# A change to a kernel

A Trainium2 kernel in raw Bass for eight cores. Each change is traced through the code before it is run; then its result is given, and at the end why.

## The inputs

From the reference program:

~~~python
kernel_name = 'mk_adaln_d1_jaxref_r4_85a4fd'
_drawn_inputs = setup_inputs
def setup_inputs(seed: int=0):
    np.random.seed(seed)
    _w = jnp.asarray
    def _L0_attn_setup():
        import jax, jax.numpy as jnp
        import numpy as np
        B, SQ, H = (2, 512, 512)
        NH = 16
        HN = H // NH
        key = jax.random.key(seed)
        ks = jax.random.split(key, 6)
        query = jax.random.normal(ks[0], (B, SQ, H), dtype=jnp.float32)
        k_in = jax.random.normal(ks[1], (B, SQ, H), dtype=jnp.float32)
        v_in = jax.random.normal(ks[2], (B, SQ, H), dtype=jnp.float32)
        Wqkv = jax.random.normal(ks[3], (3 * H, H), dtype=jnp.float32) * (1.0 / np.sqrt(H))
        Wproj = jax.random.normal(ks[4], (H, H), dtype=jnp.float32) * (1.0 / np.sqrt(H))
        bproj = jnp.zeros((H,), dtype=jnp.float32)
        return {'query': query, 'key': k_in, 'value': v_in, 'Wqkv': Wqkv, 'Wproj': Wproj, 'bproj': bproj}
    _L0_attn_in = _L0_attn_setup()
    def _L0_ffn_setup():
        import jax, jax.numpy as jnp
        import numpy as np
        DIM = 512
        HID = 1408
        ZERO_POINT = 128.0
        def _qlinear(x, wq, scale):
            W = (wq.astype(jnp.float32) - ZERO_POINT) * scale[:, None]
            return jnp.einsum('bsd,hd->bsh', x, W)
        key = jax.random.key(seed)
        ks = jax.random.split(key, 7)
        B, S = (4, 512)
        sg = jax.random.uniform(ks[1], (HID,)) * (0.02 / np.sqrt(DIM)) + 0.0001
        su = jax.random.uniform(ks[3], (HID,)) * (0.02 / np.sqrt(DIM)) + 0.0001
        sd = jax.random.uniform(ks[5], (DIM,)) * (0.02 / np.sqrt(HID)) + 0.0001
        return {'x': jax.random.normal(ks[0], (B, S, DIM), dtype=jnp.float32), 'wq_gate': jax.random.randint(ks[2], (HID, DIM), 0, 64, dtype=jnp.int32), 's_gate': sg, 'wq_up': jax.random.randint(ks[4], (HID, DIM), 0, 64, dtype=jnp.int32), 's_up': su, 'wq_down': jax.random.randint(ks[6], (DIM, HID), 0, 64, dtype=jnp.int32), 's_down': sd}
    _L0_ffn_in = _L0_ffn_setup()
    _L0_c = _w((lambda *s: np.random.randn(*s).astype(np.float32) * 0.05)(2, 512))
    _L0_wmod = _w((lambda *s: np.random.randn(*s).astype(np.float32) * 0.05)(512, 6 * 512) * 512 ** (-0.5))
    _d = {'L0_attn_query': _L0_attn_in['query'], 'L0_attn_key': _L0_attn_in['key'], 'L0_attn_value': _L0_attn_in['value'], 'L0_attn_Wqkv': _L0_attn_in['Wqkv'], 'L0_attn_Wproj': _L0_attn_in['Wproj'], 'L0_attn_bproj': _L0_attn_in['bproj'], 'L0_ffn_wq_gate': _L0_ffn_in['wq_gate'], 'L0_ffn_s_gate': _L0_ffn_in['s_gate'], 'L0_ffn_wq_up': _L0_ffn_in['wq_up'], 'L0_ffn_s_up': _L0_ffn_in['s_up'], 'L0_ffn_wq_down': _L0_ffn_in['wq_down'], 'L0_ffn_s_down': _L0_ffn_in['s_down'], 'L0_c': _L0_c, 'L0_wmod': _L0_wmod}
    _x0 = _d['L0_attn_query']
    _d['L0_attn_query'] = jax.random.normal(jax.random.fold_in(jax.random.key(seed), 1), (2, 1024, 512), dtype=_x0.dtype)
    del _x0
    return _d
def setup_inputs(seed=0):
    import zlib
    import numpy as np
    out = dict(_drawn_inputs(seed))
    spreads = {'L0_attn_bproj': (0.0, 0.334)}
    factors = {'L0_attn_Wqkv': 3.369,
     'L0_attn_Wproj': 3.366,
     'L0_ffn_s_gate': 8.0,
     'L0_ffn_s_up': 8.0,
     'L0_ffn_s_down': 8.0}
    for name, (base, spread) in spreads.items():
        noise = np.random.default_rng([zlib.crc32(name.encode()), seed]).standard_normal(out[name].shape)
        drawn = base * np.exp(spread * noise) if base else spread * noise
        out[name] = jnp.asarray(drawn.astype(out[name].dtype))
    for name, factor in factors.items():
        out[name] = (out[name] * factor).astype(out[name].dtype)
    return out
~~~

## The kernel

This version passes the check below. Parts that the changes do not touch are left out, as marked.

~~~python
import numpy as np
import concourse.bass as bass
import concourse.mybir as mybir
from concourse.bass_utils import run_bass_kernel_spmd
FP32 = mybir.dt.float32
FP32R = mybir.dt.float32r
INT32 = mybir.dt.int32
UINT32 = mybir.dt.uint32
ALU = mybir.AluOpType
ACT = mybir.ActivationFunctionType
AX = mybir.AxisListType
CORES = 8
P = 128
B, SEQ, D = 2, 1024, 512
NTOK = B * SEQ
NH, HD = 16, 32
QUARTERS = CORES // B
OWN = SEQ // QUARTERS
OT = OWN // P
KT = D // P
CH_HEADS = NH // B
HG = P // HD
NHG = CH_HEADS // HG
NG = B * NHG
KV = CH_HEADS * HD
HID = 1408
HT = HID // P
BANK = 512
CH = BANK
NCH = NTOK // CH
CT = CH // P
NKT = SEQ // P
NMOD = 6
CA, SA, GA, GB, CB, SB = range(NMOD)
MOD_COLUMNS = (1, 0, 2, 5, 4, 3)
EPS = 1e-5
GATE_FLOOR = 0.25
ZERO_POINT = 128.0
EXACT_R = 2048.0
NORM = float(np.float32(1.0) / np.sqrt(np.float32(HD)))
USES = [("P", 0, CA), ("S", 0, CA), ("P", 0, SA), ("S", 0, SA), ("K", 0, 0), ("K", 0, 1), ("Q", 0, 0), ("V", 0, 0), ("V", 0, 1),
        ("K", 1, 0), ("K", 1, 1), ("V", 1, 0), ("P", 1, GA), ("V", 1, 1), ("P", 1, GB),
        ("K", 2, 0), ("K", 2, 1), ("Q", 2, 0), ("V", 2, 0), ("V", 2, 1), ("S", 2, GA), ("S", 2, GB),
        ("K", 3, 0), ("K", 3, 1), ("V", 3, 0), ("P", 3, CB), ("V", 3, 1), ("P", 3, SB)]
USE_AT = {use: n for n, use in enumerate(USES)}
STAGED = [use for use in USES if use[0] in "KQ"]
K_ROWS, Q_ROWS = (0, 0, 1), (0, 1, 0)
STACK = len(K_ROWS) * HD
MROWS = HG * OT
FULL = STACK + MROWS
ROUNDS = HG * OT * 2
UNITS = NG * NKT
PAIRS = UNITS // 2
PSLOTS = 4
PROJ_AT = {3 * NKT: 0, 3 * NKT + 2: 1}
LOW_ORDER = (2, 0, 3, 1)
CLOCK_STEPS = 6
PIECES = 8
PIECES_IN = {u: 1 for u in (*range(1, NKT + 4), *range(NKT + 6, 2 * NKT + 3), 3 * NKT - 2)} | {3 * NKT - 1: 2, 3 * NKT: 2, 3 * NKT + 1: 2, 3 * NKT + 2: 1}
assert sum(PIECES_IN.values()) == 3 * PIECES
ROUND_ORDER = [(g, h, qt, half) for b in range(B) for half in range(2)
               for g in range(b * NHG, (b + 1) * NHG) for h in range(HG) for qt in range(OT)]
FIRST_ROUND = {ch: ch * NHG * HG * OT for ch in range(NCH)}
LAST_ROUND = {g: max(n for n, r in enumerate(ROUND_ORDER) if r[0] == g) for g in range(NG)}
ROUNDS_IN = {("V", 1, 0): 5, ("P", 1, GA): 1, ("V", 1, 1): 5, ("P", 1, GB): 1, ("K", 2, 0): 2, ("K", 2, 1): 2,
             ("Q", 2, 0): 3, ("V", 2, 0): 5, ("V", 2, 1): 5, ("S", 2, GA): 1, ("S", 2, GB): 1, ("K", 3, 0): 1,
             ("K", 3, 1): 2, ("V", 3, 0): 6, ("P", 3, CB): 2, ("V", 3, 1): 6, ("P", 3, SB): 2}
TURN_X = (("V", 0, 0), ("V", 1, 0), ("K", 2, 1))
SECOND_SPLIT = (("V", 0, 0), ("V", 1, 0), ("Q", 2, 0))
VECTOR_SPLIT = 2
VECTOR_HIGH = 1
STATS_AT = (None, ("V", 0, 0), ("V", 1, 0))
NORM_AT = (("K", 1, 0), ("V", 1, 1))
FIRST_TURN = ("K", 3, 0)
TURN_AT = NKT // 2
INVERT_AT = (NKT, 5, 5, 3)
HIGH_AT = {2 * NKT - 1: 0, 3 * NKT - 1: 1, 4 * NKT - 2: 2}
LOW_AT = {2 * NKT: 0, 3 * NKT: 1, 4 * NKT - 1: 2}
WP_HI_AT = {1: NG - 1}
WP_LO_AT = {2: NG - 1}
STEP_ROUNDS = (2, 0, 2, 0, 2, 0, 0, 0) + (2, 0, 2, 0, 0, 0, 0, 0) + (2, 0, 2, 0, 0, 0, 0, 0)
assert sum(ROUNDS_IN.values()) + sum(STEP_ROUNDS) == NG * ROUNDS
def build(nc, x, cT, wmod, wq, wk, wv, wproj, bproj, wg, sg, wu, su, wd, sd, out):
    base = (nc.sbuf_base + 31) // 32 * 32
    mark = [base]
    def place(name, shape, dtype, at=None):
        size = 4 * int(np.prod(shape[1:]))
        where = mark[0] if at is None else at
        t = nc.alloc_sbuf_tensor_at(name, shape, dtype, offset=where)
        if at is None:
            mark[0] = where + (size + 31) // 32 * 32
        return t, where
    ident, _ = place("ident", [P, P], FP32)
    ones, _ = place("ones", [P, HD], FP32)
    quarter, _ = place("quarter", [P, HD], FP32)
# ... lines 96 to 100 left out
    modcol, _ = place("modcol", [P, NMOD, KT, B], FP32)
# ... lines 102 to 118 left out
        t, at = place(f"k_stack{b}", [P, NHG, HG, SEQ], FP32R)
        k_stack.append(t), at_kst.append(at)
        t, at = place(f"q_stack{b}", [P, NHG, HG, OWN], FP32R)
# ... lines 122 to 130 left out
        t, at = place(f"hT_lo{slot}", [P, KT, CH], FP32R)
        hT_lo.append(t)
        hT_full.append(place(f"hT_full{slot}", [P, KT, CH], FP32, at=at)[0])
        for part in parts:
# ... lines 135 to 169 left out
    xs, _ = place("xs", [P, 2, KT, OWN], FP32R, at=at_kst[1] + 8 * HT * OWN)
# ... lines 171 to 173 left out
    x2full, _ = place("x2full", [P, KT, OWN], FP32, at=at_v + 16 * OWN)
    xn2, _ = place("xn2", [P, OT, D], FP32, at=at_wmod)
    yy, _ = place("yy", [P, OT, D], FP32, at=at_wmod + 4 * OT * D)
    S = nc.alloc_psum_tensor("S", [P, HG, BANK], FP32)
    M = nc.alloc_psum_tensor("M", [P, 2, BANK], FP32)
    A = nc.alloc_psum_tensor("A", [P, 2, BANK], FP32)
    def sem(name):
        return nc.alloc_semaphore(name)
# ... lines 182 to 210 left out
    x1_ready, var2_ready, rstd2_ready, xn2_ready, x2T_ready, x2_hi, x2_full, x2_lo, x2_hi_late, x2_full_late, x2_lo_late = (sem(n) for n in (
        "x1_ready", "var2_ready", "rstd2_ready", "xn2_ready", "x2T_ready", "x2_hi", "x2_full", "x2_lo", "x2_hi_late", "x2_full_late", "x2_lo_late"))
# ... lines 213 to 215 left out
    def wait(eng, semaphore, value):
        if value > 0:
            eng.wait_ge(semaphore, value)
    KINDS = ("K", "Q", "V")
    COPIED_ROW = 16 * HG
    def wait_keys(eng, ch):
        eng.wait_ge(k_restacked[ch], 2 * COPIED_ROW)
        eng.wait_ge(k_copied[ch], COPIED_ROW)
    def wait_queries(eng, b):
        eng.wait_ge(q_restacked[b], COPIED_ROW)
        eng.wait_ge(q_copied[b], 2 * COPIED_ROW)
    def staging(use):
        kind, _, i = use
        return q_stage if kind == "Q" else stage[:, i, :, :]
    def restack_keys(eng, ch, rows, copied=k_restacked):
        wait_evacuated(eng, ("K", ch, NHG - 1))
        at = ch % (NCH // B) * CH
        for row in rows:
            for h in range(HG):
                to = k_stack[ch // (NCH // B)][HD * row:HD * (row + 1), :, h, at:at + CH]
                of = stage[HD * h:HD * (h + 1), :, K_ROWS[row], :]
                eng.dma_start(to.bitcast(FP32), of.bitcast(FP32)).then_inc(copied[ch], 16)
    def restack_queries(eng, b, rows, copied=q_restacked):
        wait_evacuated(eng, ("Q", b * (NCH // B), 0))
        for row in rows:
            for h in range(HG):
                to = q_stack[b][HD * row:HD * (row + 1), :, h, :]
                of = q_stage[HD * h:HD * (h + 1), Q_ROWS[row], :].rearrange("d (g t) -> d g t", g=NHG)
                eng.dma_start(to.bitcast(FP32), of.bitcast(FP32)).then_inc(copied[b], 16)
    def rounds_in(use):
        first = sum(ROUNDS_IN.get(u, 0) for u in USES[:USE_AT[use]])
        return range(first, first + ROUNDS_IN.get(use, 0))
    TURNED = rounds_in(FIRST_TURN).stop
    assert LAST_ROUND[0] < TURNED
    def rounds_of(u):
        first = sum(ROUNDS_IN.values()) + sum(STEP_ROUNDS[:u])
        return range(first, first + sum(STEP_ROUNDS[u:u + 1]))
    def sums_to(j):
        return sum(not direct(before) for before in range(j + 1))
    def direct(j):
        return j == PAIRS - 1
    def pieces_of(u):
        first = sum(PIECES_IN.get(before, 0) for before in range(u))
        return range(first, first + PIECES_IN.get(u, 0))
    def uses_of(ch):
        return [use for use in USES if use[1] == ch]
    def wait_evacuated(eng, use):
        n = USE_AT[use]
        eng.wait_ge(bank_free[n % 2], n // 2 + 1)
    def by_width(eng, program, wide_weights, weights):
        eng.wait_ge(wide_ready, 1)
        is_wide = eng.value_load(wide[0:1, 0:1])
        with eng.If(is_wide == 0):
            program(weights)
        with eng.Else():
            program(wide_weights)
    def if_wide(eng, program):
        eng.wait_ge(wide_ready, 1)
        is_wide = eng.value_load(wide[0:1, 0:1])
        with eng.If(is_wide != 0):
            program()
    columns_done, columns_ready = sem("columns_done"), sem("columns_ready")
    def ctx_home(g):
        return A[:, g % 2, 0:OWN]
    def turned_x2(kt):
        return S[:, kt // 2, kt % 2 * OWN:(kt % 2 + 1) * OWN]
    def turned_m(g):
        return S[0:FULL, 0, 0:P] if g == 0 else M[0:FULL, 0, 0:P]
    def max_columns(g):
        at = MROWS * (g % 2 == 0)
        return slice(at, at + FULL)
    def gate_bank(ht):
        return A[:, 0, 0:OWN] if ht == 0 else S[:, ht % 2 * 2, 0:OWN]
    def up_bank(ht):
        return A[:, 1, 0:OWN] if ht == 0 else S[:, ht % 2 * 2 + 1, 0:OWN]
    block = nc.Block()
    block.__enter__()
    @block.sync
    def _(sp):
        def load_x(ch):
            wait(sp, xT_ready, (ch - 1) * KT)
            sp.dma_start(xin[:, ch % 2, :, :], x[ch]).then_inc(x_loaded[ch % 2], 16)
        def load_mod(n):
            wait(sp, use_done, USE_AT[next(use for use in USES if use[0] == "P" and use[2] == n - 2)] + 1 if n >= 2 else 0)
            sp.dma_start(wmod_sb[:, n % 2, :, :], wmod[n]).then_inc(wmod_loaded[n % 2], 16)
        def load_w(part):
            sp.dma_start(w_raw[:, part, :, :], (wk, wq, wv)[part]).then_inc(w_loaded[part], 16)
# ... lines 303 to 334 left out
        def reload_weights():
            sp.wait_ge(conv_ready, 3 * PIECES)
            for j, w in enumerate((wg, wu, wd)):
                sp.dma_start(ffn_raw[j][:, :], w).then_inc(ffn_loaded[j], 16)
        if_wide(sp, reload_weights)
        for half in range(2):
            columns = slice(half * D // 2, (half + 1) * D // 2)
            sp.wait_ge(y_ready[0], half + 1)
            sp.dma_start(out[0:P, columns], yy[:, 0, columns]).then_inc(stored, 16)
        sp.wait_ge(stored, 16 * 2 * OT)
    @block.tensor
    def _(pe):
        def mod_partial(n, bank):
            for kt in range(KT):
                rows = slice(HD * kt, HD * (kt + 1))
                mm = pe.matmul(bank[rows, :], cond[:, kt, :], wmod_sb[:, n % 2, kt, :], start=True, stop=True, tile_position=(0, HD * kt))
            return mm
        def mod_sum(n, bank):
            if n in (GA, GB):
                return pe.matmul(bank, own_row[:, :], partial[:, n % 2, :], start=True, stop=True)
            for jt in range(KT):
                mm = pe.matmul(bank[:, jt * B:(jt + 1) * B], partial[:, n % 2, jt * P:(jt + 1) * P], quarter[:, 0:B], start=True, stop=True)
            return mm
        def turn_x(ch, tiles):
            pe.wait_ge(xn_ready, ch + 1)
            for kt in tiles:
                wait(pe, hT_full_ready, (ch - 1) * KT + kt + 1)
                if ch > VECTOR_HIGH:
                    pe.wait_ge(hT_hi_ready, (ch - 1) * KT + kt + 1)
                for i in range(CT):
                    mm = pe.transpose(S[:, kt, i * P:(i + 1) * P], xin[:, ch % 2, i, kt * P:(kt + 1) * P], ident[:, :])
                mm.then_inc(xT_ready, 1)
        def three(target, left, right, kt, first, last):
            (left_hi, left_lo), (right_hi, right_lo) = left, right
            pe.matmul(target, left_lo, right_hi, start=first, stop=False)
            pe.matmul(target, left_hi, right_lo, start=False, stop=False)
            return pe.matmul(target, left_hi, right_hi, start=False, stop=last)
        def keys_high(n, tiles, rounds):
            _, ch, i = USES[n]
            for kt in tiles:
                pe.wait_ge(hT_hi_ready, ch * KT + kt + 1)
                for w in (w_hi, w_lo):
                    pe.matmul(A[:, n % 2, :], w[0][:, kt, i * P:(i + 1) * P], hT_hi[ch % 2][:, kt, :], start=(kt == 0 and w is w_hi), stop=False)
                key_rounds(rounds, kt)
        def key_rounds(rounds, step):
            for left in rounds[step * len(rounds) // (2 * KT):(step + 1) * len(rounds) // (2 * KT)]:
                max_scores(left)
        def keys_low(n, rounds):
            _, ch, i = USES[n]
            for kt in range(KT):
                pe.wait_ge(hT_lo_ready, ch * KT + kt + 1)
                mm = pe.matmul(A[:, n % 2, :], w_hi[0][:, kt, i * P:(i + 1) * P], hT_lo[ch % 2][:, kt, :], start=False, stop=(kt == KT - 1))
                if kt == KT - 1:
                    mm.then_inc(use_done, 1)
                key_rounds(rounds, KT + kt)
        def project(n):
# ... lines 391 to 397 left out
            elif kind == "S":
                wait_evacuated(pe, next(use for use in USES if use[0] == "P" and use[2] == i))
                mm = mod_sum(i, bank)
            else:
# ... lines 402 to 412 left out
                for tile in range(2):
                    for kt in range(KT):
# ... lines 415 to 424 left out
                        if tile == 1 and kt == KT - 1:
                            mm.then_inc(use_done, 1)
                        step = tile * KT + kt
                        for left in rounds[step * len(rounds) // (2 * KT):(step + 1) * len(rounds) // (2 * KT)]:
                            max_scores(left)
                return
            mm.then_inc(use_done, 1)
            for left in rounds:
                max_scores(left)
        def max_scores(n):
            g, h, qt, half = ROUND_ORDER[n]
            b, hg = g // NHG, g % NHG
            if n in FIRST_ROUND.values():
                ch = b * (NCH // B) + half
                wait_keys(pe, ch)
                if half == 0:
                    wait_queries(pe, b)
            wait(pe, max_done, n - 1)
            pe.matmul(M[:, n % 2, :], q_stack[b][0:STACK, hg, h, qt * P:(qt + 1) * P],
                      k_stack[b][0:STACK, hg, h, half * BANK:(half + 1) * BANK], start=True, stop=True).then_inc(max_ready, 1)
        def turn_m(g, rounds):
            pe.wait_ge(nmax_ready, g + 1)
            if g == 0:
                pe.wait_ge(columns_cleared, 1)
                pe.wait_ge(hT_full_ready, NCH * KT)
                pe.wait_ge(hT_hi_ready, NCH * KT)
            else:
                pe.wait_ge(max_done, rounds)
                wait(pe, mrow_ready, g)
            pe.transpose(turned_m(g), nmax[:, max_columns(g)], ident[:, :]).then_inc(m_turned, 1)
        def scores(u):
            g, kt = u // NKT, u % NKT
# ... lines 457 to 464 left out
            for h in range(HG):
                mm = pe.matmul(S[:, u % 2 * 2 + h // 2, h % 2 * OWN:(h % 2 + 1) * OWN], k_stack[b][0:FULL, hg, h, kt * P:(kt + 1) * P],
                               q_stack[b][0:FULL, hg, h, :], start=True, stop=True)
            mm.then_inc(scores_ready, 1)
        def pv(u):
            g, kt = u // NKT, u % NKT
            b, hg = g // NHG, g % NHG
            pe.wait_ge(exp_done, u + 1)
            if kt == 0:
                wait(pe, ctx_lo_ready, (g - 1) * OT)
            for h in range(HG):
                at = (hg * HG + h) * HD
                mm = pe.matmul(A[HD * h:HD * (h + 1), g % 2, 0:OWN], v[:, b * NKT + kt, at:at + HD], probs[:, u % PSLOTS, h, :],
                               start=(kt == 0), stop=(kt == NKT - 1), tile_position=(0, HD * h), skip_group_check=True)
            mm.then_inc(pv_done, 1)
        def den(j, tiles=range(2)):
            g = 2 * j // NKT
# ... lines 482 to 491 left out
            if tiles[-1] == 1:
                mm.then_inc(den_done, 1)
        def proj(g):
            if g == 0:
                pe.wait_ge(wp_lo_ready, NG)
                pe.wait_ge(mrow_ready, NG)
            for tt in range(OT):
                pe.wait_ge(ctx_lo_ready, g * OT + tt + 1)
                tokens = slice(tt * P, (tt + 1) * P)
                three(M[:, tt, :], [c[:, g % 2, tokens] for c in (ctx_hi, ctx_lo)], [w[:, g, :] for w in (wp_hi, wp_lo)],
                      g, g == 0, False).then_inc(proj_ready, 1)
        def add_residual(tt):
            pe.wait_ge(residual_ready, tt + 1)
            pe.matmul(M[:, tt, :], ident[:, :], x1[:, tt, :], start=False, stop=False)
        def last_proj(tt):
            g, tokens = NG - 1, slice(tt * P, (tt + 1) * P)
            pe.wait_ge(ctx_hi_ready, g * OT + tt + 1)
            for w in (wp_hi, wp_lo):
                pe.matmul(M[:, tt, :], ctx_hi[:, g % 2, tokens], w[:, g, :], start=False, stop=False)
            if tt == 0:
                pe.wait_ge(last_lo_ready, 1)
            else:
                pe.wait_ge(ctx_lo_ready, g * OT + 1)
            pe.matmul(M[:, tt, :], ctx_lo[:, g % 2, tokens], wp_hi[:, g, :], start=False, stop=True).then_inc(proj_ready, 1)
        def keep_clock(steps, bank):
            for _ in range(steps):
                pe.matmul(bank, ident[:, :], ident[:, :], start=True, stop=True)
# ... lines 519 to 539 left out
        for u in range(0, UNITS, 2):
# ... lines 541 to 555 left out
            if u >= 4 and not direct((u - 4) // 2):
                den((u - 4) // 2)
            if kt == 0 and g > 0 and direct(u // 2 - 1):
                den(u // 2 - 1)
            if u in PROJ_AT:
                proj(PROJ_AT[u])
            if kt == TURN_AT and g + 1 < NG:
                turn_m(g + 1, rounds_of(u + 1).stop)
        pv(UNITS - 2)
# ... lines 565 to 569 left out
        add_residual(0)
        last_proj(0)
        add_residual(1)
        last_proj(1)
        pe.wait_ge(ctx_lo_ready, (NG - 1) * OT)
        pe.wait_ge(exp_done, UNITS)
        for at, n in enumerate((CB, SB)):
            mod_sum(n, A[:, 0, at * KT * B:(at + 1) * KT * B]).then_inc(columns_done, 1)
        keep_clock(CLOCK_STEPS, S[:, 0, 0:P])
        for part, (tt, tiles) in enumerate(((0, range(KT)), (1, range(KT // 2)), (1, range(KT // 2, KT)))):
            pe.wait_ge(xn2_ready, part + 1)
            for kt in tiles:
                mm = pe.transpose(turned_x2(kt)[:, tt * P:(tt + 1) * P], xn2[:, tt, kt * P:(kt + 1) * P], ident[:, :])
                if tt == 1:
                    mm.then_inc(x2T_ready, 1)
        def ffn(weights):
            def typed(a):
                return a if weights is ffn_w_r else a.bitcast(FP32)
            if weights is ffn_w:
                pe.wait_ge(wide_conv_ready, 3)
            gate_w, up_w, down_w = weights
            gate_w, up_w = (w[:, :].rearrange("p (t n) -> p t n", t=KT) for w in (gate_w, up_w))
            down_w = down_w[:, :].rearrange("p (t n) -> p t n", t=HT)
            def gate_up(ht, w, bank):
                for h in range(2):
                    for kt in range(KT):
                        mm = pe.matmul(bank, w[:, kt, ht * P:(ht + 1) * P], typed(xs[:, h, kt, :]),
                                       start=(h + kt == 0), stop=(h * kt == KT - 1))
                return mm
            def down(ht, tt, parts=range(2)):
                for h in parts:
                    if ht < HT - 1:
                        pe.wait_ge((h_hi, h_lo)[h], ht + 1)
                    else:
                        pe.wait_ge((h_hi, h_lo_last)[h], (HT, 1)[h])
                    mm = pe.matmul(M[:, tt, :], typed(hs[:, h, ht, tt * P:(tt + 1) * P]), down_w[:, ht, :],
                                   start=(h + ht == 0), stop=(h * ht == HT - 1))
                return mm
            for h, order in enumerate((range(KT), LOW_ORDER)):
                for n, kt in enumerate(order):
                    if kt < KT // 2:
                        pe.wait_ge((x2_hi, x2_lo)[h], kt + 1)
                    else:
                        pe.wait_ge((x2_hi_late, x2_lo_late)[h], kt + 1 - KT // 2)
                    for ht in range(2):
                        for w, bank, done in ((gate_w, gate_bank(ht), gate_done), (up_w, up_bank(ht), up_done)):
                            mm = pe.matmul(bank, w[:, kt, ht * P:(ht + 1) * P], typed(xs[:, h, kt, :]), start=(h + n == 0), stop=(h * n == KT - 1))
                            if h * n == KT - 1:
                                mm.then_inc(done, 1)
            pe.wait_ge(x2_full, KT // 2)
            pe.wait_ge(x2_full_late, KT // 2)
            for ht in range(2, HT):
                wait(pe, silu_done, ht - 1 if ht > 2 else 0)
                gate_up(ht, gate_w, gate_bank(ht)).then_inc(gate_done, 1)
                wait(pe, gated_ready, ht - 1 if ht > 2 else 0)
                gate_up(ht, up_w, up_bank(ht)).then_inc(up_done, 1)
                if ht == 2:
                    pe.wait_ge(conv_ready, 3 * PIECES)
                    pe.wait_ge(x1_ready, 1)
                down(ht - 2, 0)
                if ht > 2:
                    down(ht - 3, 1)
            down(HT - 2, 0)
            down(HT - 3, 1)
            down(HT - 1, 0).then_inc(down_done, 1)
            down(HT - 2, 1)
            down(HT - 1, 1).then_inc(down_done, 1)
        pe.wait_ge(conv_ready, 2 * PIECES)
        pe.wait_ge(ctx_ready, NG * OT)
        pe.wait_ge(columns_ready, 2)
        by_width(pe, ffn, ffn_w, ffn_w_r)
    @block.scalar
    def _(act):
# ... lines 643 to 648 left out
        def high_w(part):
            act.wait_ge(w_loaded[part], 16)
            nc.scalar.activation(w_hi[part][:, :, :], w_raw[:, part, :, :], ACT.Copy).then_inc(w_hi_ready[part], 1)
        def split_x(ch, tiles):
# ... lines 653 to 656 left out
            for kt in tiles:
# ... lines 658 to 660 left out
                nc.scalar.activation(hT_full[ch % 2][:, kt, :], S[:, kt, :], ACT.Identity, bias=modcol[:, SA, kt, b:b + 1],
                                     scale=modcol[:, CA, kt, b:b + 1]).then_inc(hT_full_ready, 1)
                if ch < VECTOR_HIGH:
                    continue
                nc.scalar.activation(hT_hi[ch % 2][:, kt, :], S[:, kt, :], ACT.Identity, bias=modcol[:, SA, kt, b:b + 1],
                                     scale=modcol[:, CA, kt, b:b + 1]).then_inc(hT_hi_ready, 1)
        def evacuate(n):
            kind, ch, i = USES[n]
# ... lines 669 to 672 left out
            if kind == "P":
                wait(act, use_done, next((USE_AT[u] + 1 for u in USES if u[0] == "S" and u[2] == i - 2), 0))
                wait(act, gates_ready, 1 if i in (CB, SB) else 0)
                nc.scalar.activation(partial[:, i % 2, :], bank, ACT.Copy).then_inc(bank_free[n % 2], 1)
            elif kind in "KQ":
# ... lines 678 to 681 left out
                act.wait_ge(w_lo_ready[2 if kind == "Q" else i], 1)
                nc.scalar.activation(staging(USES[n])[:, 0, :], bank, ACT.Copy, scale=NORM if kind == "Q" else 1.0).then_inc(part_hi, 1)
            elif kind == "V":
                at = ch * CT + 2 * i
                nc.scalar.activation(v[:, at:at + 2, :], bank.rearrange("p (t n) -> p t n", t=2), ACT.Copy).then_inc(bank_free[n % 2], 1)
            else:
                nc.scalar.activation(gate_raw[:, i - GA, :], bank, ACT.Copy).then_inc(bank_free[n % 2], 1)
        def copy_first_m():
            act.wait_ge(m_turned, 1)
            for r in range(MROWS):
                row = nc.scalar.activation(q_stack[0][STACK:FULL, 0, r // OT, r % OT * P:(r % OT + 1) * P], turned_m(0)[STACK:FULL, :],
                                           ACT.Identity, scale=ident[STACK:FULL, STACK + r:STACK + r + 1])
            row.then_inc(mrow_ready, 1)
        def high_proj(part):
            act.wait_ge(wp_gated, 1)
            nc.scalar.activation(wp_hi[:, part, :], wp_raw[:, part, :], ACT.Copy).then_inc(wp_hi_ready, 1)
        def high_ctx(g):
            for half in range(OT):
                at = slice(half * P, (half + 1) * P)
                act.wait_ge(ctx_ready, (g + 1) * OT)
                wait(act, proj_ready, (g - 1) * OT)
                nc.scalar.activation(ctx_hi[:, g % 2, at], ctx_home(g)[:, at], ACT.Copy).then_inc(ctx_hi_ready, 1)
        for use in uses_of(0)[:4]:
# ... lines 705 to 736 left out
                if direct(j):
                    act.wait_ge(den_done, j + 1)
                else:
                    act.wait_ge(pair_done, sums_to(j))
            nc.scalar.activation(probs[:, u % PSLOTS, :, :].rearrange("p h t -> p (h t)"),
                                 S[:, u % 2 * 2:u % 2 * 2 + 2, :].rearrange("p h t -> p (h t)"), ACT.Exp).then_inc(exp_done, 1)
            if u in WP_HI_AT:
                high_proj(WP_HI_AT[u])
            if u in HIGH_AT:
                high_ctx(HIGH_AT[u])
        nc.scalar.activation(spare[:, :], ones[:, 0:1], ACT.Silu)
        act.wait_ge(columns_ready, 2)
        for part, ready in ((xs[:, 0, :, :], x2_hi), (x2full, x2_full)):
            for kt in range(KT // 2):
                act.wait_ge(x2T_ready, KT // 2)
                nc.scalar.activation(part[:, kt, :], turned_x2(kt), ACT.Identity,
                                     bias=modcol[:, SB, kt, 0:1], scale=modcol[:, CB, kt, 0:1]).then_inc(ready, 1)
        act.wait_ge(xn2_ready, OT + 1)
        nc.scalar.activation(x1[:, :, :], M[:, :, :], ACT.Copy).then_inc(x1_ready, 1)
        act.wait_ge(small_loaded, 32)
        for ht in range(HT + 1):
            if ht < HT:
                act.wait_ge(gate_done, ht + 1)
                wait(act, gated_ready, ht - 1)
                nc.scalar.activation(gsil[:, ht % 2, :], gate_bank(ht), ACT.Silu, scale=sg_col[:, ht:ht + 1]).then_inc(silu_done, 1)
            if ht >= 1:
                act.wait_ge(gated_ready, ht)
                nc.scalar.activation(hs[:, 0, ht - 1, :], gated[:, (ht - 1) % 2, :], ACT.Copy).then_inc(h_hi, 1)
            if ht == 3:
                act.wait_ge(x1_ready, 1)
                nc.scalar.activation(A[:, 1, :], x1[:, 1, :], ACT.Copy).then_inc(x1_in_psum, 1)
        for half in range(2):
            columns = slice(half * D // 2, (half + 1) * D // 2)
            act.wait_ge(y_ready[1], half + 1)
            act.dma_start(out[P:2 * P, columns], yy[:, 1, columns]).then_inc(stored, 16)
    @block.vector
    def _(dve):
        links = [0]
        def link(instruction):
            links[0] += 1
            instruction.then_inc(dve_chain, 1)
            dve.wait_ge(dve_chain, links[0])
        def stats_x(ch, tiles=range(CT)):
            dve.wait_ge(x_loaded[ch % 2], 16 * (ch // 2 + 1))
            wait(dve, rstd_ready, ch)
            for i in tiles:
                last = nc.vector.bn_stats(stats[:, i, :], xin[:, ch % 2, i, :])
            if tiles[-1] < CT - 1:
                return
            link(last)
            for i in range(CT):
                last = nc.vector.bn_aggr(meanvar[:, i, :], stats[:, i, :])
            last.then_inc(var_ready, 1)
        def norm_x(ch, tiles=range(CT)):
            dve.wait_ge(rstd_ready, ch + 1)
            for i in tiles:
                last = nc.vector.tensor_scalar(xin[:, ch % 2, i, :], xin[:, ch % 2, i, :], meanvar[:, i, 0:1], rstd[:, i:i + 1],
                                               ALU.subtract, ALU.mult)
            if tiles[-1] == CT - 1:
                last.then_inc(xn_ready, 1)
        def copy_columns(n, bank):
            return nc.vector.tensor_scalar(modcol[:, n, :, :].rearrange("p t b -> p (t b)"), bank[:, 0:KT * B],
                                           1.0 if n in (CA, CB) else 0.0, None, ALU.add)
        def evacuate(n):
            kind, ch, i = USES[n]
            bank = A[:, n % 2, :]
            if kind == "S" and i not in (GA, GB):
                dve.wait_ge(use_done, n + 1)
                copy_columns(i, bank).then_inc(bank_free[n % 2], 1)
            if kind in "KQ":
                to = staging(USES[n])
                dve.wait_ge(part_hi, STAGED.index(USES[n]) + 1)
                nc.vector.scalar_tensor_tensor(to[:, 1, :], bank, NORM if kind == "Q" else 1.0, to[:, 0, :].bitcast(FP32),
                                               ALU.mult, ALU.subtract).then_inc(bank_free[n % 2], 1)
        def take_max(n):
            g, h, qt, half = ROUND_ORDER[n]
            dve.wait_ge(max_ready, n + 1)
            nc.vector.tensor_reduce(half_max[:, g, h, qt, half:half + 1], M[:, n % 2, :], AX.X, ALU.max).then_inc(max_done, 1)
            if n == LAST_ROUND[g]:
                dve.wait_ge(max_done, n + 1)
                dve.wait_ge(columns_cleared, 1)
                wait(dve, m_turned, g if g % 2 else g - 1)
                columns = max_columns(g)
                nc.vector.tensor_reduce(nmax[:, columns.start + STACK:columns.stop].rearrange("p (h q) -> p h q", h=HG), half_max[:, g, :, :, :], AX.X, ALU.max, negate=True).then_inc(nmax_ready, 1)
        def low_w(part):
            dve.wait_ge(w_hi_ready[part], 1)
            nc.vector.tensor_tensor(w_lo[part][:, :, :], w_raw[:, part, :, :], w_hi[part][:, :, :].bitcast(FP32),
                                    ALU.subtract).then_inc(w_lo_ready[part], 1)
        def split_x(ch):
            def high(kt):
                dve.wait_ge(hT_full_ready, ch * KT + kt + 1)
                nc.vector.tensor_copy(hT_hi[ch % 2][:, kt, :], hT_full[ch % 2][:, kt, :]).then_inc(hT_hi_ready, 1)
# ... lines 829 to 838 left out
        def copy_m(g):
            dve.wait_ge(m_turned, g + 1)
            dve.wait_ge(mrow_ready, g)
            nc.vector.tensor_tensor(q_stack[g // NHG][STACK:FULL, g % NHG, :, :].rearrange("p h (q t) -> p (h q) t", q=OT),
                                    turned_m(g)[STACK:FULL, :].unsqueeze(1).broadcast_to([MROWS, MROWS, P]),
                                    ident[STACK:FULL, STACK:FULL].unsqueeze(2).broadcast_to([MROWS, MROWS, P]), ALU.mult).then_inc(mrow_ready, 1)
        def invert(g, half):
            at = slice(half * P, (half + 1) * P)
            dve.wait_ge(den_done, (g + 1) * NKT // 2)
            nc.vector.reciprocal(rden[:, at], A[:, g % 2, OWN + at.start:OWN + at.stop]).then_inc(rden_ready, 1)
        def scale_ctx(g, half):
            at = slice(half * P, (half + 1) * P)
            dve.wait_ge(pv_done, (g + 1) * NKT)
            dve.wait_ge(rden_ready, g * OT + half + 1)
            nc.vector.tensor_tensor(ctx_home(g)[:, at], A[:, g % 2, at], rden[:, at], ALU.mult).then_inc(ctx_ready, 1)
        def last_ctx(half):
            g, at = NG - 1, slice(half * P, (half + 1) * P)
            dve.wait_ge(pv_done, UNITS)
            dve.wait_ge(rden_ready, g * OT + half + 1)
            dve.wait_ge(proj_ready, (g - 1) * OT)
            for to, ready in ((ctx_hi[:, g % 2, at], ctx_hi_ready), (ctx[:, at], ctx_ready)):
                nc.vector.tensor_tensor(to, A[:, g % 2, at], rden[:, at], ALU.mult).then_inc(ready, 1)
        def low_ctx(g, half):
            at = slice(half * P, (half + 1) * P)
            dve.wait_ge(ctx_hi_ready, (g + 1) * OT)
            nc.vector.tensor_tensor(ctx_lo[:, g % 2, at], ctx_home(g)[:, at], ctx_hi[:, g % 2, at].bitcast(FP32), ALU.subtract).then_inc(ctx_lo_ready, 1)
        gate_rows, gate_in = (t[:, :, :].rearrange("p g n -> p (g n)") for t in (gates, gate_raw))
        def size_gates():
            for n in (GA, GB):
                wait_evacuated(dve, ("S", 2, n))
            link(nc.vector.scalar_tensor_tensor(gate_rows, gate_in, -1.0, gate_in, ALU.mult, ALU.max))
        def sign_gates():
            nc.vector.tensor_scalar(gate_rows, gate_rows, GATE_FLOOR, 2.0, ALU.max, ALU.mult)
            nc.vector.tensor_scalar(gate_in, gate_in, 0.0, -0.5, ALU.is_ge, ALU.add).then_inc(gates_sized, 1)
        def convert_weights(j, piece):
            at = slice(piece * HT * D // PIECES, (piece + 1) * HT * D // PIECES)
            dve.wait_ge(ffn_loaded[j], 16)
            nc.vector.tensor_scalar(ffn_w_r[j][:, at], ffn_raw[j][:, at].bitcast(UINT32), -ZERO_POINT, None, ALU.add, ALU.max,
                                    accum_out=wmax[:, j, piece:piece + 1]).then_inc(conv_ready, 1)
        def largest_weights():
            dve.wait_ge(conv_ready, 3 * PIECES)
            nc.vector.tensor_reduce(wmax1[:, :], wmax[:, :, :], AX.XY, ALU.max).then_inc(wmax_reduced, 1)
        def find_width():
            dve.wait_ge(wmax_spread, 16)
            link(nc.vector.tensor_reduce(wmax_all[:, :], wmax_row[:, :], AX.X, ALU.max))
            nc.vector.tensor_scalar(wide[:, :], wmax_all[:, :], EXACT_R, None, ALU.is_gt).then_inc(wide_ready, 1)
        def restore_weights():
            for j in range(3):
                dve.wait_ge(ffn_loaded[j], 32)
                nc.vector.tensor_scalar(ffn_w[j][:, :], ffn_raw[j][:, :], -ZERO_POINT, None, ALU.add).then_inc(wide_conv_ready, 1)
        dve.wait_ge(consts_ready, 1)
        link(nc.vector.tensor_reduce(quarter[:, :], ident[:, :].rearrange("p (j r) -> p r j", j=KT), AX.X, ALU.add))
# ... lines 891 to 893 left out
        for use in uses_of(0)[:4]:
# ... lines 895 to 920 left out
        for u in range(UNITS):
# ... lines 922 to 924 left out
            if kt == TURN_AT + 1 and g + 1 < NG:
                copy_m(g + 1)
            if kt - INVERT_AT[g] in range(OT) and g >= 1:
                invert(g - 1, kt - INVERT_AT[g])
                scale_ctx(g - 1, kt - INVERT_AT[g])
# ... lines 930 to 937 left out
        for half in range(OT):
            invert(NG - 1, half)
            last_ctx(half)
        dve.wait_ge(ctx_ready, NG * OT)
        nc.vector.tensor_tensor(ctx_lo[:, (NG - 1) % 2, P:OWN], ctx[:, P:OWN], ctx_hi[:, (NG - 1) % 2, P:OWN].bitcast(FP32),
                                ALU.subtract).then_inc(ctx_lo_ready, 1)
        for tt in range(OT):
            dve.wait_ge(proj_ready, (NG - 1) * OT + tt + 1)
            link(nc.vector.bn_stats(stats[:, tt, :], M[:, tt, :]))
            link(nc.vector.bn_aggr(meanvar[:, tt, :], stats[:, tt, :]))
            nc.vector.tensor_scalar(var_eps[:, tt:tt + 1], meanvar[:, tt, 1:2], EPS, None, ALU.add).then_inc(var2_ready, 1)
        for tt, columns in ((0, slice(0, D)), (1, slice(0, D // 2)), (1, slice(D // 2, D))):
            dve.wait_ge(rstd2_ready, tt + 1)
            nc.vector.tensor_scalar(xn2[:, tt, columns], M[:, tt, columns], meanvar[:, tt, 0:1], rstd[:, tt:tt + 1],
                                    ALU.subtract, ALU.mult).then_inc(xn2_ready, 1)
        dve.wait_ge(columns_done, 2)
        for at, n in enumerate((CB, SB)):
            copy_columns(n, A[:, 0, at * KT * B:(at + 1) * KT * B]).then_inc(columns_ready, 1)
        dve.wait_ge(columns_ready, 2)
        dve.wait_ge(x2T_ready, KT)
        for part, ready in ((xs[:, 0, :, :], x2_hi_late), (x2full, x2_full_late)):
            for kt in range(KT // 2, KT):
                nc.vector.tensor_scalar(part[:, kt, :], turned_x2(kt), modcol[:, CB, kt, 0:1],
                                        modcol[:, SB, kt, 0:1], ALU.mult, ALU.add).then_inc(ready, 1)
        for n, kt in enumerate(range(KT // 2, KT)):
            dve.wait_ge(x2_hi_late, n + 1)
            dve.wait_ge(x2_full_late, n + 1)
            nc.vector.tensor_tensor(xs[:, 1, kt, :], x2full[:, kt, :], xs[:, 0, kt, :].bitcast(FP32), ALU.subtract).then_inc(x2_lo_late, 1)
        if_wide(dve, restore_weights)
        dve.wait_ge(small_loaded, 32)
        for ht in range(HT):
            dve.wait_ge(up_done, ht + 1)
            dve.wait_ge(silu_done, ht + 1)
            wait(dve, h_lo, ht - 1)
            nc.vector.scalar_tensor_tensor(gated[:, ht % 2, :], up_bank(ht), su_col[:, ht:ht + 1], gsil[:, ht % 2, :],
                                           ALU.mult, ALU.mult).then_inc(gated_ready, 1)
        dve.wait_ge(h_hi, HT)
# ... lines 975 to 977 left out
        for tt in range(OT):
# ... lines 979 to 981 left out
        dve.wait_ge(x1_in_psum, 1)
        for columns in (slice(0, D // 2), slice(D // 2, D)):
            nc.vector.tensor_tensor(yy[:, 1, columns], yy[:, 1, columns], A[:, 1, columns], ALU.add).then_inc(y_ready[1], 1)
    @block.gpsimd
    def _(pool):
        links = [0]
        def link(instruction):
            links[0] += 1
            instruction.then_inc(pool_chain, 1)
            pool.wait_ge(pool_chain, links[0])
# ... lines 992 to 995 left out
        nc.gpsimd.affine_select(out=ident[:, :], in_=ident[:, :], compare_op=ALU.not_equal, fill=1.0, base=0,
                                pattern=[[-1, P]], channel_multiplier=1).then_inc(consts_ready, 1)
        def root(tiles, ready):
            link(nc.gpsimd.tensor_scalar(var_eps[:, tiles], meanvar[:, tiles, 1], EPS, None, ALU.add))
            nc.gpsimd.tensor_tensor(rstd[:, tiles], var_eps[:, tiles], minus_half[:, tiles], ALU.pow).then_inc(ready, 1)
        def low_x(ch):
            for kt in range(KT):
                n = ch * KT + kt
                pool.wait_ge(hT_hi_ready, n + 1)
                pool.wait_ge(hT_full_ready, n + 1)
                nc.gpsimd.tensor_tensor(hT_lo[ch % 2][:, kt, :], hT_full[ch % 2][:, kt, :], hT_hi[ch % 2][:, kt, :].bitcast(FP32),
                                        ALU.subtract).then_inc(hT_lo_ready, 1)
        def ones_row(g):
            nc.gpsimd.memset(k_stack[g // NHG][STACK:FULL, g % NHG, :, :].bitcast(FP32), 1.0).then_inc(ones_ready, 1)
            pool.wait_ge(ones_ready, g + 1)
# ... lines 1011 to 1036 left out
        def low_proj(part):
            pool.wait_ge(wp_hi_ready, part + 1)
            nc.gpsimd.tensor_tensor(wp_lo[:, part, :], wp_raw[:, part, :], wp_hi[:, part, :].bitcast(FP32), ALU.subtract).then_inc(wp_lo_ready, 1)
        for part in range(NG - 1):
# ... lines 1041 to 1057 left out
                for tt in range(OT):
                    nc.gpsimd.tensor_tensor(x1[:, tt, :], x1[:, tt, :], bproj_bc[:, :], ALU.add).then_inc(residual_ready, 1)
        pool.wait_ge(ctx_ready, (NG - 1) * OT + 1)
        pool.wait_ge(ctx_hi_ready, (NG - 1) * OT + 1)
        nc.gpsimd.tensor_tensor(ctx_lo[:, (NG - 1) % 2, 0:P], ctx[:, 0:P], ctx_hi[:, (NG - 1) % 2, 0:P].bitcast(FP32),
                                ALU.subtract).then_inc(last_lo_ready, 1)
        for tt in range(OT):
            pool.wait_ge(var2_ready, tt + 1)
            nc.gpsimd.tensor_tensor(rstd[:, tt:tt + 1], var_eps[:, tt:tt + 1], minus_half[:, tt:tt + 1], ALU.pow).then_inc(rstd2_ready, 1)
        for kt in range(KT // 2):
            pool.wait_ge(x2_hi, kt + 1)
            pool.wait_ge(x2_full, kt + 1)
            nc.gpsimd.tensor_tensor(xs[:, 1, kt, :], x2full[:, kt, :], xs[:, 0, kt, :].bitcast(FP32), ALU.subtract).then_inc(x2_lo, 1)
        for ht in range(HT - 1):
            pool.wait_ge(h_hi, ht + 1)
            nc.gpsimd.tensor_tensor(hs[:, 1, ht, :], gated[:, ht % 2, :], hs[:, 0, ht, :].bitcast(FP32), ALU.subtract).then_inc(h_lo, 1)
        pool.wait_ge(x1_ready, 1)
        pool.wait_ge(y_scaled, 1)
        for columns in (slice(0, D // 2), slice(D // 2, D)):
            nc.gpsimd.tensor_tensor(yy[:, 0, columns], yy[:, 0, columns], x1[:, 0, columns], ALU.add).then_inc(y_ready[0], 1)
    block.__exit__(None, None, None)
def split_inputs(a):
    def columns(w, tiles):
        return np.ascontiguousarray(w.reshape(tiles, P, -1).transpose(1, 0, 2))
    x, c = a["L0_attn_query"], a["L0_c"]
    w_heads = a["L0_attn_Wqkv"].reshape(NH, 3, HD, D)
    shared = {
        "wmod": np.ascontiguousarray(np.stack([columns(a["L0_wmod"][:, m * D:(m + 1) * D], KT) for m in MOD_COLUMNS])),
        "bproj": np.ascontiguousarray(a["L0_attn_bproj"]),
        "wg": columns(a["L0_ffn_wq_gate"].T, KT).reshape(P, HT * D),
        "wu": columns(a["L0_ffn_wq_up"].T, KT).reshape(P, HT * D),
        "wd": columns(a["L0_ffn_wq_down"].T, HT).reshape(P, HT * D),
        "sg": np.ascontiguousarray(a["L0_ffn_s_gate"].reshape(HT, P).T),
        "su": np.ascontiguousarray(a["L0_ffn_s_up"].reshape(HT, P).T),
# ... lines 1092 to 1094 left out
    for core in range(CORES):
# ... lines 1096 to 1102 left out
        for name, part in (("wq", 0), ("wk", 1), ("wv", 2)):
# ... lines 1104 to 1108 left out
INPUTS = ("x", "cT", "wmod", "wq", "wk", "wv", "wproj", "bproj", "wg", "sg", "wu", "su", "wd", "sd")
def build_program(shapes):
    nc = bass.Bass("TRN2", target_bir_lowering=False)
    args = [nc.dram_tensor(name, shape, dtype, kind="ExternalInput").ap() for name, shape, dtype in shapes]
    out = nc.dram_tensor("out", (OWN, D), FP32, kind="ExternalOutput").ap()
    build(nc, *args, out)
    return nc
def kernel(**inputs):
    maps = split_inputs({name: np.asarray(a) for name, a in inputs.items()})
    nc = build_program([(name, maps[0][name].shape, mybir.dt.from_np(maps[0][name].dtype)) for name in INPUTS])
    result = run_bass_kernel_spmd(nc, maps, core_ids=list(range(CORES)))
    out = np.empty((B, SEQ, D), np.float32)
    for core in range(CORES):
        batch, quarter = core // QUARTERS, core % QUARTERS
        out[batch, quarter * OWN:(quarter + 1) * OWN] = result.results[core]["out"]
    return out
~~~

## The check

Each version is built for the chip and then run in the instruction-level simulator with its race detector on. The run must end, and the outputs must be finite and agree with the reference within bounds. A version can fail by a data race, a semaphore race, a deadlock, NaN or inf, wrong values, a read of memory that it has not written, or a refusal by the build. The simulator fills memory that was never written with NaN and refuses most reads of bytes that still belong to an earlier tile.

## Change 1, to the kernel above

~~~diff
--- before.py
+++ after.py
@@ -275,10 +275,11 @@
         with eng.If(is_wide != 0):
             program()
     columns_done, columns_ready = sem("columns_done"), sem("columns_ready")
+    first_hi, first_full = sem("first_hi"), sem("first_full")
     def ctx_home(g):
         return A[:, g % 2, 0:OWN]
-    def turned_x2(kt):
-        return S[:, kt // 2, kt % 2 * OWN:(kt % 2 + 1) * OWN]
+    def turned_x2(tt, kt):
+        return S[:, tt, kt * P:(kt + 1) * P]
     def turned_m(g):
         return S[0:FULL, 0, 0:P] if g == 0 else M[0:FULL, 0, 0:P]
     def max_columns(g):
@@ -579,9 +580,8 @@
         for part, (tt, tiles) in enumerate(((0, range(KT)), (1, range(KT // 2)), (1, range(KT // 2, KT)))):
             pe.wait_ge(xn2_ready, part + 1)
             for kt in tiles:
-                mm = pe.transpose(turned_x2(kt)[:, tt * P:(tt + 1) * P], xn2[:, tt, kt * P:(kt + 1) * P], ident[:, :])
-                if tt == 1:
-                    mm.then_inc(x2T_ready, 1)
+                mm = pe.transpose(turned_x2(tt, kt), xn2[:, tt, kt * P:(kt + 1) * P], ident[:, :])
+            mm.then_inc(x2T_ready, 1)
         def ffn(weights):
             def typed(a):
                 return a if weights is ffn_w_r else a.bitcast(FP32)
@@ -605,6 +605,7 @@
                     mm = pe.matmul(M[:, tt, :], typed(hs[:, h, ht, tt * P:(tt + 1) * P]), down_w[:, ht, :],
                                    start=(h + ht == 0), stop=(h * ht == HT - 1))
                 return mm
+            pe.wait_ge(first_hi, KT)
             for h, order in enumerate((range(KT), LOW_ORDER)):
                 for n, kt in enumerate(order):
                     if kt < KT // 2:
@@ -616,6 +617,7 @@
                             mm = pe.matmul(bank, w[:, kt, ht * P:(ht + 1) * P], typed(xs[:, h, kt, :]), start=(h + n == 0), stop=(h * n == KT - 1))
                             if h * n == KT - 1:
                                 mm.then_inc(done, 1)
+            pe.wait_ge(first_full, KT)
             pe.wait_ge(x2_full, KT // 2)
             pe.wait_ge(x2_full_late, KT // 2)
             for ht in range(2, HT):
@@ -746,11 +748,17 @@
                 high_ctx(HIGH_AT[u])
         nc.scalar.activation(spare[:, :], ones[:, 0:1], ACT.Silu)
         act.wait_ge(columns_ready, 2)
+        def modulate_x2(part, tt, kt):
+            return nc.scalar.activation(part[:, kt, tt * P:(tt + 1) * P], turned_x2(tt, kt), ACT.Identity,
+                                        bias=modcol[:, SB, kt, 0:1], scale=modcol[:, CB, kt, 0:1])
+        act.wait_ge(x2T_ready, 1)
+        for part, ready in ((xs[:, 0, :, :], first_hi), (x2full, first_full)):
+            for kt in (*range(KT // 2, KT), *range(KT // 2)):
+                modulate_x2(part, 0, kt).then_inc(ready, 1)
+        act.wait_ge(x2T_ready, OT + 1)
         for part, ready in ((xs[:, 0, :, :], x2_hi), (x2full, x2_full)):
             for kt in range(KT // 2):
-                act.wait_ge(x2T_ready, KT // 2)
-                nc.scalar.activation(part[:, kt, :], turned_x2(kt), ACT.Identity,
-                                     bias=modcol[:, SB, kt, 0:1], scale=modcol[:, CB, kt, 0:1]).then_inc(ready, 1)
+                modulate_x2(part, 1, kt).then_inc(ready, 1)
         act.wait_ge(xn2_ready, OT + 1)
         nc.scalar.activation(x1[:, :, :], M[:, :, :], ACT.Copy).then_inc(x1_ready, 1)
         act.wait_ge(small_loaded, 32)
@@ -947,18 +955,21 @@
             link(nc.vector.bn_aggr(meanvar[:, tt, :], stats[:, tt, :]))
             nc.vector.tensor_scalar(var_eps[:, tt:tt + 1], meanvar[:, tt, 1:2], EPS, None, ALU.add).then_inc(var2_ready, 1)
         for tt, columns in ((0, slice(0, D)), (1, slice(0, D // 2)), (1, slice(D // 2, D))):
+            if tt == 1 and columns.start == 0:
+                dve.wait_ge(columns_done, 2)
+                for at, n in enumerate((CB, SB)):
+                    copy_columns(n, A[:, 0, at * KT * B:(at + 1) * KT * B]).then_inc(columns_ready, 1)
             dve.wait_ge(rstd2_ready, tt + 1)
             nc.vector.tensor_scalar(xn2[:, tt, columns], M[:, tt, columns], meanvar[:, tt, 0:1], rstd[:, tt:tt + 1],
                                     ALU.subtract, ALU.mult).then_inc(xn2_ready, 1)
-        dve.wait_ge(columns_done, 2)
-        for at, n in enumerate((CB, SB)):
-            copy_columns(n, A[:, 0, at * KT * B:(at + 1) * KT * B]).then_inc(columns_ready, 1)
         dve.wait_ge(columns_ready, 2)
-        dve.wait_ge(x2T_ready, KT)
+        dve.wait_ge(x2T_ready, OT + 1)
         for part, ready in ((xs[:, 0, :, :], x2_hi_late), (x2full, x2_full_late)):
             for kt in range(KT // 2, KT):
-                nc.vector.tensor_scalar(part[:, kt, :], turned_x2(kt), modcol[:, CB, kt, 0:1],
+                nc.vector.tensor_scalar(part[:, kt, P:OWN], turned_x2(1, kt), modcol[:, CB, kt, 0:1],
                                         modcol[:, SB, kt, 0:1], ALU.mult, ALU.add).then_inc(ready, 1)
+        dve.wait_ge(first_hi, KT // 2)
+        dve.wait_ge(first_full, KT // 2)
         for n, kt in enumerate(range(KT // 2, KT)):
             dve.wait_ge(x2_hi_late, n + 1)
             dve.wait_ge(x2_full_late, n + 1)
@@ -1067,6 +1078,7 @@
         for kt in range(KT // 2):
             pool.wait_ge(x2_hi, kt + 1)
             pool.wait_ge(x2_full, kt + 1)
+            pool.wait_ge(first_full, KT)
             nc.gpsimd.tensor_tensor(xs[:, 1, kt, :], x2full[:, kt, :], xs[:, 0, kt, :].bitcast(FP32), ALU.subtract).then_inc(x2_lo, 1)
         for ht in range(HT - 1):
             pool.wait_ge(h_hi, ht + 1)
~~~

### Trace

1. The hunks in order.
 - New semaphores `first_hi` and `first_full`. `turned_x2(kt)` becomes `turned_x2(tt, kt)`, which maps to `S[:, tt, kt*P:(kt+1)*P]`.
 - PE transposes: the target moves, and `x2T_ready` rises once per part instead of once per tile of tt 1.
 - `ffn`: added waits `first_hi >= KT` and `first_full >= KT`.
 - ACT: eight activations on token tile 0 for all four kt, then four on token tile 1 for kt 0 and 1.
 - DVE: `copy_columns` moves between the first and second `xn2` writes. The late part covers only `P:OWN`, and waits on `first_hi` and `first_full` at 2 are added.
 - Pool: added wait `first_full >= KT`.

2. Semaphore counts. The parts are (0, kt 0..3), (1, kt 0..1) and (1, kt 2..3). `mm.then_inc(x2T_ready, 1)` now sits outside the kt loop, so the value is 1, 2, 3. ACT waits for 1 and then `OT + 1` = 3; DVE waits for 3. The Trainium skill's TensorE page says MATMULs complete in program order, so value 1 covers all four tiles of tt 0 and value 3 covers everything. These counts close.

3. Can the moved `copy_columns` deadlock? DVE waits `columns_done >= 2` after the first `xn2_ready` increment. PE issues both `mod_sum` calls with `columns_done` before its transposes. Their waits are `ctx_lo_ready >= (NG-1)*OT` and `exp_done >= UNITS`, neither of which needs `xn2`. The preceding `last_proj(1)` needs `ctx_lo_ready >= g*OT+1`, which DVE supplies before its statistics loop. ACT waits `columns_ready >= 2` and then `x2T_ready >= 1`. The first needs PE's sums; the second needs `xn2_ready` 1. There is no cycle.

4. Does the moved copy collide on bank A0? PE's next write to `A[:, 0, ...]` is `gate_bank(0)` in `ffn`, behind `pe.wait_ge(columns_ready, 2)`. Both sums are finished at `columns_done` 2. This closes. `modcol` CB and SB are written by DVE and read by ACT after `columns_ready` 2; DVE itself keeps `dve.wait_ge(columns_ready, 2)` before its own reads.

5. Who writes each byte of `xs[:, 0]` and `x2full`? Columns 0:128 of kt 0..3 come from ACT, in order kt 2, 3, 0, 1, under `first_hi` then `first_full`. Columns 128:256 of kt 0, 1 come from ACT under `x2_hi` and `x2_full`. Columns 128:256 of kt 2, 3 come from DVE under the late pair. Coverage is complete.

6. Do the low-part readers wait enough?
 - DVE's subtraction reads all 256 columns of kt 2 and 3. `first_hi >= 2` and `first_full >= 2` cover kt 2 and 3 because of the rotated order.
 - Pool reads kt 0 and 1 with `first_full >= 4`, `x2_hi` and `x2_full`. It has no `first_hi` wait. Does that leave a race? `first_full` 4 comes from an ACT instruction queued after all `first_hi` ones, and the ScalarE queue is strict FIFO by the Trainium skill's PSUM page. The passing kernel's `copy_first_m` likewise signals only its last of four writes. This closes.
 - PE reads high parts after `first_hi >= 4` plus the per-kt waits. Low parts follow `x2_lo` and `x2_lo_late`.

7. Is the earlier start of ACT's writes into `xs` safe over `k_stack[1]`, and `x2full` over `v`? Their printed readers are PE's `scores` and `pv`, earlier on PE than the transpose that raises `x2T_ready` to 1. In-order completion covers them.

8. PE against ACT in S. With `x2T_ready` = 1, ACT reads `S[:, 0, :]`, bank 0, all 512 columns. PE meanwhile writes parts 1 and 2 into `S[:, 1, ...]`, bank 1. Banks differ. ACT touches bank 1 only after value 3, when PE has finished it. In `ffn`, the first two tiles use A0, A1, S2 and S3. Tile 2 uses `S[:, 0]` and `S[:, 1]`, after `first_full >= 4`, `x2_full >= 2` and `x2_full_late >= 2`. Those cover every read of S0 and S1. This closes.

9. ACT against DVE in S. Under the old map, kt 0 and 1 lay at `S[:, 0, ...]` and kt 2 and 3 at `S[:, 1, ...]`. ACT took the first pair and DVE the second, so the two readers used different banks. Under the new map:
 - ACT: `modulate_x2(part, 1, kt)` for kt 0, 1 reads `S[:, 1, 0:128]` and `S[:, 1, 128:256]`.
 - DVE: `turned_x2(1, kt)` for kt 2, 3 reads `S[:, 1, 256:384]` and `S[:, 1, 384:512]`.
 All are 128 partitions of the single 2 KiB bank S1, so all four quadrants are shared. Question: does anything order the two sets?

10. ACT's reads wait on `columns_ready` 2 and `x2T_ready` 3. DVE's wait on `columns_ready` 2 and `x2T_ready` 3. `dve.wait_ge(first_hi, KT // 2)` stands after DVE's PSUM reads and concerns ACT's tile 0 work only. ACT has no wait on `x2_hi_late` or `x2_full_late`, and DVE has none on `x2_hi` or `x2_full`. The two sets are unordered.

11. Can they overlap in time? ACT runs eight 128-column activations on bank 0 from value 1; the Trainium skill's errata row gives (172+128)/1.2, about 250 ns each, near 2 µs. Over the same span DVE normalises two halves and PE transposes four tiles; then DVE makes four reads at about (120+128)/0.96, 260 ns each. ACT's bank 1 reads can begin while the later DVE reads run, depending on how long the middle chain takes. Nothing keeps them apart on any schedule.

12. Does read against read count? The Trainium skill's PSUM page states that ScalarE and VectorE reading one bank and quadrant together raise `PSUM_COLLISION`, even at disjoint columns, with colliding reads returning wrong data. The printed kernel keeps to this elsewhere: `high_ctx` waits `ctx_ready` for both halves before reading either, and `low_ctx` waits for all of `ctx_hi_ready` even for half 0. Follow-through: step 9 is a PSUM bank conflict.

13. Remaining operands: ACT activation with per-partition bias and scale reading PSUM and writing SBUF at `[128, 128]`, and DVE `tensor_scalar` with the same shapes, are legal forms already used at 256 columns. Two extra semaphores are a small growth; the total cannot be formed from the printed lines.

14. Weighing: counts, coverage and progress hold, and values would be right without collisions. The one fault is unordered ACT and DVE reading of bank S1. It depends on the check treating two reads of one bank as a conflict, which leaves some room for a pass. The forecast is a bank conflict reported as a race.

Verdict before the run: it fails with a data race (chance of passing: 24 in 100).

### Result

The version failed with a data race.

~~~text
PsumBankConflict: PSUM bank conflict (core 0): DVE READ(S) and the earlier Activation READ(S) both use PSUM bank 1, partitions 0-31, and nothing orders them: the earlier instruction is Activation instruction #128 and engine DVE is only synchronized with Activation instructions through #118.
Prior Instruction I-2378 : ACT Activation out=[dt.float32r@xs_114_set+128:[[2048, 128], [1, 128]]] in=[dt.float32@S_set+512:[[2048, 128], [1, 128]], dt.float32@modcol_51_set+40:[[48, 128], [1, 1]], dt.float32@modcol_51_set+32:[[48, 128], [1, 1]], 0] func=ActivationFunctionType.Identity  update:S[x2_hi]++1
Current Instruction I-2869 : DVE TensorScalarPtr out=[dt.float32r@xs_114_set+640:[[2048, 128], [1, 128]]] in=[dt.float32@S_set+768:[[2048, 128], [1, 128]], dt.float32@modcol_51_set+36:[[48, 128], [1, 1]], dt.float32@modcol_51_set+44:[[48, 128], [1, 1]]] op0=AluOpType.mult reverse0=False op1=AluOpType.add reverse1=False apply_transpose=False is_tensor_scalar_addr=False is_scalar_tensor_tensor=False is_tensor_tensor_scan=False negate_second_output=False  update:S[x2_hi_late]++1
~~~

## Trying a fix

Steps 9 to 12 found this: Activation #128 (x2_hi) reads S+512 and DVE's x2_hi_late reads S+768, both bank 1; DVE knows Activation through #118. A repair must separate them; remapping does it without a new wait: tile 0 to S2, tile 1 split over S0 and S1.

~~~diff
--- before.py
+++ after.py
@@ -280,5 +280,5 @@
         return A[:, g % 2, 0:OWN]
     def turned_x2(tt, kt):
-        return S[:, tt, kt * P:(kt + 1) * P]
+        return S[:, kt // 2 if tt else 2, kt * P:(kt + 1) * P]
     def turned_m(g):
         return S[0:FULL, 0, 0:P] if g == 0 else M[0:FULL, 0, 0:P]
~~~

ACT reads S2, then S0, while DVE reads only S1. PE fills S0 and S1 while ACT reads S2. The new risk is S2 as gate_bank(1): its first write waits for x2_hi at 1, queued on ACT after every tile 0 read. Scores in S2 are finished at exp_done 64. No count changes. What remains is a fault hidden behind this one, perhaps from a left-out line, so a pass is likely. Chance of passing: 88 in 100.

The patched version passed the check.

The run confirms the cause: one remapped line passes, though the patched version was not run on a chip. It cures the fault by giving ACT's and DVE's unordered tile 1 reads separate banks. It adds no wait and gives up no part of the change. In the forecast, "exp_done 64" is false: `UNITS` is 4 * 8 = 32. The conclusion on S2 stands, since PE waits for `UNITS`.

## Why change 1 failed

The rule is the one on the Trainium skill's PSUM page: ScalarE and VectorE reads of one bank and quadrant must not overlap, even at disjoint columns. Before the change, `kt // 2` in the map protected these lines: it gave each reader its own bank, so no wait was needed. On a chip the error would be raised, and values mostly read wrong, whenever the reads overlap (not run).

The trace in hindsight. The forecast before the first run was right, and for the right cause. Step 9 decided it by placing both readers in bank S1; steps 10 and 12 supplied the missing order and the rule.

Step 6 is false in "signals only its last of four writes": `copy_first_m` loops over `range(MROWS)`, and `HG * OT` = 4 * 2 = 8. Step 7 is false in "Their printed readers are PE's `scores` and `pv`": `max_scores` also reads `k_stack`, likewise earlier on PE, so its conclusion stands. Step 7 also leans on `scores`, which is partly left out.

The result settles step 14's doubt: the checker does count two reads of one bank as a conflict. The patched version kept the change's counts and waits and passed, so the check found nothing else wrong in them. The durations in step 11 are estimates, not measured.

To carry over. When a change re-maps PSUM tiles that two engines share, list the bank and quadrants each engine reads or writes before and after. Accesses of two engines that come to share a bank and quadrant, two reads included, need an order between them, even at disjoint columns, or a map that keeps them in different banks or quadrants.
